# Shared-expert FFN: part of each batch's down projection moved into the next batch's up projection, with the residual add, the y1 store, the x1 load and the MoE row schedule moved to match

A Trainium2 kernel in raw Bass, reviewed for correctness before it was run.

## The reference

~~~python
import numpy as np
import jax
import jax.numpy as jnp
def _softmax(x, axis=-1):
    return jax.nn.softmax(x, axis=axis)
def _gelu(x):
    return jax.nn.gelu(x, approximate=True)
def _silu(x):
    return jax.nn.silu(x)
def _sigmoid(x):
    return jax.nn.sigmoid(x)
def _layernorm(x, axis=-1, eps=1e-05):
    m = jnp.mean(x, axis=axis, keepdims=True)
    v = jnp.var(x, axis=axis, keepdims=True)
    return (x - m) / jnp.sqrt(v + eps)
def _scatter_add(tgt, idx, src, axis=0):
    return tgt.at[idx].add(src)
def _segment_sum(src, seg, n):
    return jax.ops.segment_sum(src, seg, n)
kernel_name = 'mk_seq_preln_d1_jaxref_r4_d73c2d'
def setup_inputs(seed: int=0):
    np.random.seed(seed)
    _w = jnp.asarray
    def _L0_attn_setup():
        import jax, jax.numpy as jnp
        import numpy as np
        D_MODEL = 256
        NUM_HEADS = 16
        B, S = (1, 1024)
        key = jax.random.key(seed)
        kx, kq, kk, kv, ko = jax.random.split(key, 5)
        std = (1.0 / D_MODEL) ** 0.5
        def trunc(k):
            return std * jax.random.truncated_normal(k, -3.0, 3.0, (D_MODEL, D_MODEL), dtype=jnp.float32)
        return {'x': jax.random.normal(kx, (B, S, D_MODEL), dtype=jnp.float32), 'W_Q': trunc(kq), 'W_K': trunc(kk), 'W_V': trunc(kv), 'W_O': trunc(ko)}
    _L0_attn_in = _L0_attn_setup()
    def _L0_ffn_setup():
        import jax, jax.numpy as jnp
        import numpy as np
        HIDDEN = 256
        MOE_FF = 128
        SHARED_FF = 704
        NUM_EXPERTS = 16
        TOP_K = 2
        NORM_TOPK = True
        key = jax.random.key(seed)
        ks = jax.random.split(key, 8)
        s = 0.02
        return {'layer_input': jax.random.normal(ks[0], (1, 512, HIDDEN), dtype=jnp.float32), 'gate_w': jax.random.normal(ks[1], (NUM_EXPERTS, HIDDEN), dtype=jnp.float32) * s, 'w_gate_up': jax.random.normal(ks[2], (NUM_EXPERTS, HIDDEN, 2 * MOE_FF), dtype=jnp.float32) * s, 'w_down': jax.random.normal(ks[3], (NUM_EXPERTS, MOE_FF, HIDDEN), dtype=jnp.float32) * s, 'shared_w_gate': jax.random.normal(ks[4], (SHARED_FF, HIDDEN), dtype=jnp.float32) * s, 'shared_w_up': jax.random.normal(ks[5], (SHARED_FF, HIDDEN), dtype=jnp.float32) * s, 'shared_w_down': jax.random.normal(ks[6], (HIDDEN, SHARED_FF), dtype=jnp.float32) * s, 'shared_gate_w': jax.random.normal(ks[7], (1, HIDDEN), dtype=jnp.float32) * s}
    _L0_ffn_in = _L0_ffn_setup()
    _d = {'L0_attn_x': _L0_attn_in['x'], 'L0_attn_W_Q': _L0_attn_in['W_Q'], 'L0_attn_W_K': _L0_attn_in['W_K'], 'L0_attn_W_V': _L0_attn_in['W_V'], 'L0_attn_W_O': _L0_attn_in['W_O'], 'L0_ffn_gate_w': _L0_ffn_in['gate_w'], 'L0_ffn_w_gate_up': _L0_ffn_in['w_gate_up'], 'L0_ffn_w_down': _L0_ffn_in['w_down'], 'L0_ffn_shared_w_gate': _L0_ffn_in['shared_w_gate'], 'L0_ffn_shared_w_up': _L0_ffn_in['shared_w_up'], 'L0_ffn_shared_w_down': _L0_ffn_in['shared_w_down'], 'L0_ffn_shared_gate_w': _L0_ffn_in['shared_gate_w']}
    _x0 = _d['L0_attn_x']
    _d['L0_attn_x'] = jax.random.normal(jax.random.fold_in(jax.random.key(seed), 1), (8, 512, 256), dtype=_x0.dtype)
    del _x0
    return _d
def reference(L0_attn_x, L0_attn_W_Q, L0_attn_W_K, L0_attn_W_V, L0_attn_W_O, L0_ffn_gate_w, L0_ffn_w_gate_up, L0_ffn_w_down, L0_ffn_shared_w_gate, L0_ffn_shared_w_up, L0_ffn_shared_w_down, L0_ffn_shared_gate_w):
    def _L0_attn_ref(x, W_Q, W_K, W_V, W_O):
        import jax, jax.numpy as jnp
        import numpy as np
        D_MODEL = 256
        NUM_HEADS = 16
        B, S = (1, 1024)
        Bx, Sx, Dm = x.shape
        H = NUM_HEADS
        d_attn = Dm // H
        Q = x @ W_Q.T
        K = x @ W_K.T
        V = x @ W_V.T
        Q = Q.reshape(Bx, Sx, H, d_attn).transpose(0, 2, 1, 3)
        K = K.reshape(Bx, Sx, H, d_attn).transpose(0, 2, 1, 3)
        V = V.reshape(Bx, Sx, H, d_attn).transpose(0, 2, 1, 3)
        scale = 1.0 / jnp.sqrt(jnp.asarray(d_attn, dtype=x.dtype))
        attn = jnp.einsum('bhqd,bhkd->bhqk', Q, K) * scale
        causal = jnp.tril(jnp.ones((Sx, Sx), dtype=bool))
        attn = jnp.where(causal, attn, jnp.asarray(-jnp.inf, dtype=attn.dtype))
        probs = jax.nn.softmax(attn, axis=-1)
        y = jnp.einsum('bhqk,bhkd->bhqd', probs, V)
        y = y.transpose(0, 2, 1, 3).reshape(Bx, Sx, Dm)
        return y @ W_O.T
    def _L0_ffn_ref(layer_input, gate_w, w_gate_up, w_down, shared_w_gate, shared_w_up, shared_w_down, shared_gate_w):
        import jax, jax.numpy as jnp
        import numpy as np
        HIDDEN = 256
        MOE_FF = 128
        SHARED_FF = 704
        NUM_EXPERTS = 16
        TOP_K = 2
        NORM_TOPK = True
        B, S, D = layer_input.shape
        x = layer_input.reshape(-1, D)
        N = x.shape[0]
        shared = jax.nn.silu(x @ shared_w_gate.T) * (x @ shared_w_up.T) @ shared_w_down.T
        shared = shared * jax.nn.sigmoid(x @ shared_gate_w.T)
        logits = x @ gate_w.T
        probs = jax.nn.softmax(logits.astype(jnp.float32), axis=-1)
        rw, sel = jax.lax.top_k(probs, TOP_K)
        if NORM_TOPK:
            rw = rw / rw.sum(axis=-1, keepdims=True)
        rw = rw.astype(x.dtype)
        combine = jnp.zeros((N, NUM_EXPERTS), x.dtype).at[jnp.arange(N)[:, None], sel].set(rw)
        gu = jnp.einsum('nd,edf->nef', x, w_gate_up)
        g, h = jnp.split(gu, 2, axis=-1)
        h = jax.nn.silu(g) * h
        expert_out = jnp.einsum('nef,efd,ne->nd', h, w_down, combine)
        out = expert_out + shared
        return out.reshape(B, S, D)
    x = L0_attn_x
    x = x + _L0_attn_ref(_layernorm(x, axis=-1), L0_attn_W_Q, L0_attn_W_K, L0_attn_W_V, L0_attn_W_O)
    x = x + _L0_ffn_ref(_layernorm(x, axis=-1), L0_ffn_gate_w, L0_ffn_w_gate_up, L0_ffn_w_down, L0_ffn_shared_w_gate, L0_ffn_shared_w_up, L0_ffn_shared_w_down, L0_ffn_shared_gate_w)
    return x
_drawn_inputs = setup_inputs
def setup_inputs(seed=0):
    import zlib
    import numpy as np
    out = dict(_drawn_inputs(seed))
    spreads = {}
    factors = {'L0_ffn_gate_w': 7.261,
     'L0_ffn_w_gate_up': 6.734,
     'L0_ffn_w_down': 6.73,
     'L0_ffn_shared_w_gate': 4.117,
     'L0_ffn_shared_w_up': 4.06,
     'L0_ffn_shared_w_down': 4.078,
     'L0_ffn_shared_gate_w': 8.0}
    for name, (base, spread) in spreads.items():
        noise = np.random.default_rng([zlib.crc32(name.encode()), seed]).standard_normal(out[name].shape)
        drawn = base * np.exp(spread * noise) if base else spread * noise
        out[name] = jnp.asarray(drawn.astype(out[name].dtype))
    for name, factor in factors.items():
        out[name] = (out[name] * factor).astype(out[name].dtype)
    return out
~~~

## The kernel before

This version passed the check below.

Parts that the change does not touch are left out, as marked.

~~~python
import concourse.bass as bass
from concourse import mybir
from contextlib import ExitStack
P = 128
B, S, D = 8, 512, 256
H, DH = 16, 16
DK = D // P
TB = S // P
NT = B * TB
HU = 8
GH = 4
UNITS = H // HU
GROUPS = HU // GH
STRIP = P // GH
E = 16
LOGITS = E + 1
EPS = 1e-5
NEG = -1.0e30
SCALE = float(DH) ** -0.5
HALVES = 2
SLOTS_U = HU // HALVES
PARTS = 4
ROWS = P // HALVES
PART_M = 3
BANK = 512
PAIRS = 5
PAIR = 2 * BANK
# ... lines 28 to 37 left out
MAX_JOBS = []
# ... lines 39 to 41 left out
MAX_SPLIT = [[0, 1, 2, 3, 4, 5], [5, 6, 7, 8, 9, 11]]
BANKS = 8
# ... lines 44 to 78 left out
START_STEPS = [("moments_x", 0)] + [(kind, (0, k)) for kind, k in
                                    (("xT", 0), ("xT", 1), ("Q", 0), ("K", 0), ("Q", 1), ("K", 1), ("V", 0), ("V", 1))] + [("moments_x", 1)]
EMPTIED_BY = {"xT": "dve", "Q": "dve", "K": "dve", "max": "dve", "mT": "act", "V": "act", "oT": "dve", "oTT": "dve",
              "O": "dve", "x2T": "act", "L": "dve"}
BANKS_OF = {"S": HALVES, "PV": 1}
SPLIT_STEPS = ("xT", "Q", "K", "oTT")
# ... lines 85 to 126 left out
class Ticks(Chain):
# ... lines 128 to 130 left out
    def tick(self):
        if self.n:
            self.wait()
        self.step(self.tiny())
def exact_product(pe, out, stationary, moving, start, stop):
    (s_hi, s_lo), (m_hi, m_lo) = stationary, moving
    pe.matmul(out, s_hi, m_hi, start=start, stop=False)
    pe.matmul(out, s_hi, m_lo, start=False, stop=False)
    return pe.matmul(out, s_lo, m_hi, start=False, stop=stop)
def build_attention(nc, ctx, ident, stacks, projected, w_lo, x, wq, wk, wv, wo, gates, shared_up, shared_down, logits_all, top, index,
                    qk_dram, x1_dram, xn2_dram, xg_dram):
    f32, f32r, bf16 = mybir.dt.float32, mybir.dt.float32r, mybir.dt.bfloat16
    ALU, ACT, AX = mybir.AluOpType, mybir.ActivationFunctionType, mybir.AxisListType
    def sb(name, shape, dt):
        return ctx.enter_context(nc.sbuf_tensor(name, shape, dt))
    def ps(name, shape):
        return ctx.enter_context(nc.psum_tensor(name, shape, f32))
    def sem(name):
        return ctx.enter_context(nc.semaphore(name))
# ... lines 150 to 214 left out
    Q_PARTS, K_PARTS = (0, 0, 1), (0, 1, 0)
    WRITES_U, READS_U = 6, 2
    POOL_CONSTS = 9
    ZERO_DMAS = MOE_TILES // 4
# ... lines 219 to 230 left out
    def _(sp):
# ... lines 232 to 265 left out
        def body(it):
# ... lines 267 to 270 left out
            if before:
                if it >= 2:
                    sp.wait_ge(x1_out, 16 * (it - 1))
                    sp.wait_ge(xn2_done, it - 1)
                sp.dma_start(x1[:, :, :], x_v[it - 1]).then_inc(xres_in, 16)
            if after:
                stack_out_of_sbuf(it + 1, 0)
# ... lines 278 to 288 left out
            if before:
                sp.wait_ge(freed["dve"], plan.freed("O", (it - 1, 1))[1])
                sp.dma_start(x1_v[it - 1], x1[:, :, :]).then_inc(x1_out, 16)
            for n in range(it * 3, min(it * 3 + 3, ZERO_DMAS)):
                zero_rows(n)
# ... lines 294 to 324 left out
    def _(pool):
# ... lines 326 to 359 left out
        def norm_x1(b):
# ... lines 361 to 365 left out
            if b < B - 1:
                layer_norm(1, x1, xn2).then_inc(xn2_done, 1)
            else:
                layer_norm(1, x1, xn2, apply=False)
# ... lines 370 to 412 left out
    def _(act):
# ... lines 414 to 418 left out
        def step(kind, which):
# ... lines 420 to 422 left out
            if kind == "xT":
                act.activation(xT_hi[:, which[1], :], bank, ACT.Copy).then_inc(hi_done, 1)
            elif kind == "Q":
                if which[0]:
# ... lines 427 to 443 left out
            elif kind == "S":
                b, u, g, p = which
                G = GROUPS * (UNITS * b + u) + g
# ... lines 447 to 452 left out
            elif kind == "PV":
                b, group = which
                G = UNITS * GROUPS * b + group
# ... lines 456 to 469 left out
    def _(dve):
# ... lines 471 to 489 left out
        def step(kind, which):
# ... lines 491 to 501 left out
            elif kind == "max":
# ... lines 503 to 505 left out
                dve.tensor_reduce(out=neg_max[u][:, qt, first:first + len(heads)],
                                  in_=bank[:, 0:len(heads) * width].rearrange("p (h n) -> p h n", h=len(heads)),
                                  axis=AX.X, op=ALU.max, negate=True).then_inc(freed["dve"], 1)
            elif kind == "oT":
                dve.wait_ge(freed["dve"], plan.before("dve", kind, which))
# ... lines 511 to 516 left out
            elif kind == "O":
# ... lines 518 to 520 left out
                dve.tensor_tensor(out=x1[:, 2 * n:2 * n + 2, :], in0=bank.rearrange("p (t d) -> p t d", t=2),
                                  in1=x1[:, 2 * n:2 * n + 2, :], op=ALU.add).then_inc(freed["dve"], 1)
            elif kind == "moments_x":
                dve.wait_ge(x_in, 16 * (which + 1))
# ... lines 525 to 561 left out
    def _(pe):
# ... lines 563 to 600 left out
        def score_pair(b, u, g, p):
# ... lines 602 to 604 left out
            for kt in range(TB):
                for hh in range(GH):
                    pair, col, width = block_of(hh, kt)
                    if pair == p:
                        slot, half = divmod(g * GH + hh, HALVES)
                        rows = slice(half * ROWS, (half + 1) * ROWS)
                        made = pe.matmul(outs[half][:, col % BANK:col % BANK + width], k_st[u][b % 2][rows, slot, kt * P:(kt + 1) * P],
                                         q_st[u][b % 2][rows, slot, kt * P:S], start=True, stop=True)
            made.then_inc(scores_ready, 1)
        def p_v(b, group):
# ... lines 615 to 617 left out
            for kt in range(TB):
                for hh in range(GH):
                    pair, col, width = block_of(hh, kt)
                    made = pe.matmul(out[hh * STRIP:(hh + 1) * STRIP, kt * P:S], v_aug[b % 2][:, kt, group * GH + hh, :],
                                     probs[:, g, pair * PAIR + col:pair * PAIR + col + width], start=kt == 0, stop=kt == TB - 1)
            made.then_inc(pv_done, 1)
        def max_rows(b, u):
            out = bank_for("mT", (b, u))
            pe.wait_ge(freed["dve"], plan.freed("max", (b, u, len(MAX_JOBS) - 1, HALVES - 1))[1])
            for t in range(TB):
                made = pe.transpose(out[0:HU, t * P:(t + 1) * P], neg_max[u][:, t, :], ident[:, :])
            made.then_inc(work_ready, 1)
        def step(kind, which):
# ... lines 631 to 634 left out
            elif kind in ("Q", "K"):
                if kind == "Q" and which[1] == 0:
                    pe.wait_ge(freed["dve"], plan.freed("xT", (which[0], 1))[1])
                project_qk(kind, which)
            elif kind == "S":
                score_pair(*which)
            elif kind == "max":
                if which[3] == 0:
                    max_pair(*which[:3])
            elif kind == "mT":
                max_rows(*which)
            elif kind == "V":
                project_tokens(kind, which, (xT_hi, xT_lo), 2)
            elif kind == "PV":
                b, group = which
# ... lines 650 to 652 left out
            elif kind == "oT":
                G = UNITS * GROUPS * which[0] + which[1]
# ... lines 655 to 690 left out
FF = 704
FT = (FF + P - 1) // P
FF_LAST = FF - (FT - 1) * P
F = 128
EW = DK * 2 * F + D
UP_COLS, DOWN_COLS = DK * 2 * FF, FT * D
MOE_TILES = (2 * B * S + E * (P - 1)) // P
MOE_TILES += -MOE_TILES % 4
MOE_TILES += -MOE_TILES % 8
TILE_PAIRS = MOE_TILES // 2
FOUR = 4
assert TILE_PAIRS % FOUR == 0
X_BANK, UP_BANK, H_BANK, Y_BANK = 0, 2, 4, 6
RANK_BANK, COUNT_BANK = 6, 7
RANK_READ = 4
SLOTS = MOE_TILES * P
FIRST = 4
PARITY = B // 2
EXPERTS_FROM = [0, 0, 5, 10, 16]
TILES_BESIDE = {4: (0, 1, 1, 1, 1, 1, 2), 5: (1, 1, 1, 1, 1, 1, 1), 6: (1, 1, 1, 1, 1, 1, 1), 7: (1, 1, 1, 1, 1, 1, 1)}
assert sum(sum(v) for v in TILES_BESIDE.values()) == NT - TB
def tiles_beside(b, j):
    counts = [n for batch in range(FIRST, B) for n in TILES_BESIDE[batch]]
    first = sum(counts[:7 * (b - FIRST) + j])
    return range(first, first + TILES_BESIDE[b][j])
def ffn_views(stacks, projected, w_lo):
    up_hi, up_lo, down_hi = stacks[:, 0:UP_COLS], stacks[:, UP_COLS:2 * UP_COLS], stacks[:, 2 * UP_COLS:2 * UP_COLS + DOWN_COLS]
    down_lo = w_lo[:, 0:3].rearrange("p n k d -> p (n k d)")
    stage, rows, others = (projected[:, a:b].bitcast(mybir.dt.float32)
                           for a, b in ((0, 2 * EW), (2 * EW, 2 * EW + TB * D), (2 * EW + TB * D, 2 * EW + 2 * TB * D)))
    return ((up_hi, up_lo), (down_hi, down_lo), stage.rearrange("p (two n) -> p two n", two=2),
            rows.rearrange("p (t d) -> p t d", t=TB), others.rearrange("p (t d) -> p t d", t=TB))
def build_ffn(nc, ctx, stacks, projected, w_lo, logits_all, top, index, slots, experts_of_four, weight, gate, x1_dram, xn2_dram, xg_dram, yg_dram, y1_dram,
              ident, experts, out):
    f32, f32r, bf16 = mybir.dt.float32, mybir.dt.float32r, mybir.dt.bfloat16
    ALU, ACT, AX = mybir.AluOpType, mybir.ActivationFunctionType, mybir.AxisListType
    def sb(name, shape, dt=f32):
        return ctx.enter_context(nc.sbuf_tensor(name, shape, dt))
    def sem(name):
        return ctx.enter_context(nc.semaphore(name))
    (up_hi, up_lo), (down_hi, down_lo), stage, xn, x1 = ffn_views(stacks, projected, w_lo)
    ex = sb("ex", [P, E, 2, EW], f32r)
    places, first = {}, 2 * EW + 2 * TB * D
# ... lines 734 to 742 left out
    both, tiles_i = sb("both", [P, NT, E], bf16), sb("tiles_i", [P, E], mybir.dt.int32)
    xT_hi = stacks[:, 2 * UP_COLS + DOWN_COLS:2 * UP_COLS + DOWN_COLS + DK * S].rearrange("p (k t) -> p k t", k=DK)
    xT_lo = sb("xT_lo_f", [P, DK, S], f32r)
    silu, h = sb("silu", [P, 2, S]), sb("h", [P, 2, S])
    h_hi, h_lo = sb("h_hi", [P, FT, S], f32r), sb("h_lo", [P, FT, S], f32r)
    xgT_hi, xgT_lo = xT_hi, xT_lo
    hT_hi, hT_lo = (v[:, 0:2, 0:2 * P] for v in (h_hi, h_lo))
    silu_e, h_e = (v[:, :, 0:2 * F].rearrange("p two (t f) -> p two t f", t=2) for v in (silu, h))
    srow = sb("srow", [P, 2, TB, D])
# ... lines 752 to 755 left out
    xg = srow[:, :, :, :].rearrange("p a (two t) d -> p (a two) t d", two=2)
    y_e = [v[:, 2 * n:2 * n + 2, :] for v in (x1, y1) for n in range(2)]
    hot = y1[:, :, :].rearrange("p t d -> p (t d)").rearrange("p (c t e) -> p c t e", c=2, t=NT)
    counted = stage[:, :, :].rearrange("p two n -> p (two n)").rearrange("p (n c) -> p n c", n=3)
    sums_of = [y1[:, :, :], stage[:, :, :].rearrange("p two n -> p (two n)")[:, 0:TB * D].rearrange("p (t d) -> p t d", t=TB), x1]
    counts, incl = (counted[:, n].rearrange("p (e t) -> p e t", e=E) for n in range(2))
    excl, one_col = incl, counted[:, 2]
    rank = x1[:, 0:2, :].rearrange("p t d -> p (t d)").rearrange("p (t e) -> p t e", t=NT)
    slot_of = rank
    passed = y1[:, :, :].rearrange("p t d -> p (t d)")[:, 0:MOE_TILES // 2 * E].rearrange("p (n e) -> p n e", e=E)
    ps = ctx.enter_context(nc.psum_tensor("ps_f", [P, 8, BANK], f32))
    stage_in, w_hi_done, w_split = [sem("stage_in0"), sem("stage_in1")], sem("w_hi_done"), sem("w_split")
    xn_in, x1_in, x1_left = sem("xn_in"), sem("x1_in_f"), sem("x1_left")
    xT_ready, xT_hi_done, xT_split = sem("xT_ready"), sem("xT_hi_done"), sem("xT_split")
    up_ready, silu_done, h_done, h_hi_done, h_split = (sem(n) for n in ("up_ready", "silu_done", "h_done", "h_hi_done", "h_split"))
    down_ready, y_done = sem("down_ready"), sem("y_done")
    rows_in, scattered = [sem("rows_in0"), sem("rows_in1")], [sem("scattered0"), sem("scattered1")]
    moe_in, moe_out = ([sem(f"moe_{name}{n}") for n in range(FOUR)] for name in ("in", "out"))
# ... lines 774 to 783 left out
    rows = lambda d: d.rearrange("(b t p) d -> b p t d", p=P, t=TB)
    x1_v, xn2_v, y1_v = rows(x1_dram), rows(xn2_dram), rows(y1_dram)
    out_v = out.rearrange("b (t p) d -> b p t d", p=P)
    xg_pairs, yg_pairs = (v.rearrange("(q t) p d -> q p t d", t=2) for v in (xg_dram, yg_dram))
    SCATTERS = 2 * TB * 16
    def item(view, n):
        return view[n] if isinstance(n, int) else view[bass.ds(n, 1)].squeeze(0)
    def two_halves(ahead, first_half, between, second_half):
        for start, end, half in ((0, FIRST, first_half), (FIRST, B, second_half)):
            if start:
                between()
# ... lines 795 to 803 left out
    def expert(e, part, lo, hi):
        return ex[:, e, part, lo:hi] if isinstance(e, int) else ex[:, bass.ds(e, 1), part, lo:hi].rearrange("p o n -> p (o n)")
    def width(j):
        return P if j < FT - 1 else FF_LAST
    block = ctx.enter_context(nc.Block())
    @block.sync
    def _(sp):
        def load_xn(b):
            sp.dma_start(xn[:, :, :], item(xn2_v, b)).then_inc(xn_in, 16)
        def load_x1(b):
            sp.wait_ge(x1_left, 16 * b)
            sp.dma_start(x1[:, :, :], item(x1_v, b)).then_inc(x1_in, 16)
        def load_next_xn(b, more):
            if more:
                sp.wait_ge(xT_ready, DK * (b + 1))
                load_xn(b + 1)
        def rows_of(b):
            if b >= 2:
                sp.wait_ge(scattered[b % 2], SCATTERS * (b // 2))
            sp.dma_start(srow[:, b % 2], xn2_v[b]).then_inc(rows_in[b % 2], 16)
        def first_half(b, more):
            load_next_xn(b, more)
            if b == 0:
                sp.wait_ge(slots_ready, 1)
            load_x1(b)
            for e in range(EXPERTS_FROM[b], EXPERTS_FROM[b + 1]):
                if e >= 2:
                    sp.wait_ge(w_split, e - 1)
                sp.dma_start(stage[:, e % 2, :], experts[e]).then_inc(stage_in[e % 2], 16)
                if e % 2 and e // 2 < B - 2:
                    rows_of(e // 2 + 2)
            sp.wait_ge(y_done, TB * (b + 1))
            sp.dma_start(item(y1_v, b), x1[:, :, :]).then_inc(x1_left, 16)
        def load_pair(q, n):
            if not (isinstance(q, int) and q < FOUR):
                sp.wait_ge(m_xT, q - (FOUR - 1))
            sp.dma_start(xg[:, n], item(xg_pairs, q)).then_inc(moe_in[n], 16)
        def store_pair(q, n):
            sp.wait_ge(m_y, q + 1)
            sp.dma_start(item(yg_pairs, q), y_e[n]).then_inc(moe_out[n], 16)
        def four_pairs(q, more):
            for n in range(FOUR):
                if more:
                    load_pair(q + FOUR + n, n)
                if n >= 1:
                    store_pair(q + n - 1, n - 1)
            store_pair(q + FOUR - 1, FOUR - 1)
        def tiles():
            for par in range(2):
                sp.wait_ge(scattered[par], SCATTERS * PARITY)
            for n in range(FOUR):
                load_pair(n, n)
            sp.wait_ge(xT_ready, DK * FIRST)
            load_xn(FIRST)
            fours_loop(sp, four_pairs)
            for n in range(FOUR):
                sp.wait_ge(moe_out[n], 4 * TILE_PAIRS)
        def load_y1(b):
            sp.wait_ge(x1_left, 16 * (b + 1))
            sp.dma_start(loaded[:, b], item(y1_v, b)).then_inc(y1_in[b], 16)
        def second_half(b, more):
            load_x1(b)
            if b == FIRST:
                load_y1(0)
                load_y1(1)
            else:
                load_y1(b - 1)
            load_next_xn(b, more)
            for j in range(FT + 1):
                for m in tiles_beside(b, j):
                    old, t = divmod(m, TB)
                    if t == TB - 1:
                        sp.wait_ge(both_added, m + 1)
                        sp.dma_start(item(out_v, old), sums_of[old % 2]).then_inc(result_out[old % 2], 16)
                        if old + 2 < FIRST:
                            load_y1(old + 2)
            if more:
                sp.wait_ge(y_done, TB * (b + 1))
                sp.dma_start(item(y1_v, b), x1[:, :, :]).then_inc(x1_left, 16)
            else:
                for first in range(0, TB, 2):
                    sp.wait_ge(y_done, TB * b + first + 2)
                    sp.dma_start(item(out_v, b)[:, first:first + 2], x1[:, first:first + 2, :]).then_inc(x1_left, 16)
        for b in range(2):
            rows_of(b)
        two_halves(lambda b: None, first_half, tiles, second_half)
        for n in range(2):
            sp.wait_ge(result_out[n], 16 * ((B - n) // 2))
        sp.wait_ge(x1_left, 16 * (B + 1))
    @block.gpsimd
    def _(pool):
        xg_rows, yg_rows = (v.rearrange("n p d -> (n p) d") for v in (xg_dram, yg_dram))
        pool.iota(iota_e[:, :], pattern=[[1, E]], base=0, channel_multiplier=0, allow_small_or_imprecise_dtypes=True).then_inc(consts_done, 1)
        pool.iota(iota_t[:, :], pattern=[[1, MOE_TILES]], base=0, channel_multiplier=0, allow_small_or_imprecise_dtypes=True).then_inc(consts_done, 1)
        pool.memset(ones[:, :], 1.0).then_inc(consts_done, 1)
        pool.memset(earlier[:, :], 1.0).then_inc(consts_raw, 1)
        pool.wait_ge(consts_raw, 1)
        pool.affine_select(out=earlier[:, :], in_=earlier[:, :], compare_op=ALU.is_gt, fill=0.0, base=0,
# ... lines 902 to 919 left out
            for c in range(2):
                pool.indirect_dma_start(out=back[:, m, c, :], out_offset=None, in_=yg_rows,
                                        in_offset=bass.IndirectOffsetOnAxis(ap=slots[:, c, m:m + 1], axis=0)).then_inc(gathered[m % TB], 16)
    @block.scalar
    def _(act):
        def split_xT(b, ks=range(DK)):
            for k in ks:
                act.wait_ge(xT_ready, b * DK + (k + 1))
                act.activation(xT_hi[:, k, :], ps[:, k, :], ACT.Copy).then_inc(xT_hi_done, 1)
        def shared(b, more, beside=None):
            for j in range(FT + 1):
                n = b * FT + j
                if j < FT:
                    act.wait_ge(up_ready, n + 1)
                    act.wait_ge(h_done, n - 1 if j else n)
                    act.activation(silu[0:width(j), j % 2, :], ps[0:width(j), 2 + 2 * (j % 2), :], ACT.Silu).then_inc(silu_done, 1)
                if j > 0:
                    act.wait_ge(h_done, n)
                    if j == 1:
                        act.wait_ge(down_ready, b * 2)
                    act.activation(h_hi[0:width(j - 1), j - 1, :], h[0:width(j - 1), (j - 1) % 2, :], ACT.Copy).then_inc(h_hi_done, 1)
                if beside and j >= 1:
                    beside(j - 1)
            if more:
                split_xT(b + 1)
        def first_half(b, more):
            def split_expert(i):
                e = EXPERTS_FROM[b] + i
                if e < EXPERTS_FROM[b + 1]:
                    act.wait_ge(stage_in[e % 2], 8 * (e - e % 2) + 16)
                    act.activation(expert(e, 0, 0, EW), stage[:, e % 2, :], ACT.Copy).then_inc(w_hi_done, 1)
            shared(b, more, split_expert)
        def split_x(q, n):
            act.wait_ge(m_xT, q + 1)
            act.activation(xgT_hi[:, n % 2, :], ps[:, X_BANK + n % 2, :], ACT.Copy).then_inc(m_xT_hi, 1)
        def silu_pair(q, n):
            act.wait_ge(m_up, q + 1)
            if not is_number(q, 0, 1):
                act.wait_ge(m_h, q - 1)
            act.activation(silu_e[:, n % 2], ps[:, UP_BANK + n % 2, :].rearrange("p (t f) -> p t f", t=2)[:, :, 0:F], ACT.Silu).then_inc(m_silu, 1)
        def split_h(q, n):
            act.wait_ge(m_hT, q + 1)
            act.activation(hT_hi[:, n % 2, :], ps[:, H_BANK + n % 2, 0:2 * P], ACT.Copy).then_inc(m_hT_hi, 1)
        def result(q, n):
            act.wait_ge(m_down, q + 1)
            if not (isinstance(q, int) and q < FOUR):
                act.wait_ge(moe_out[n], 4 * (q - n))
            act.activation(y_e[n], ps[:, Y_BANK + n % 2, :].rearrange("p (t d) -> p t d", t=2), ACT.Copy).then_inc(m_y, 1)
        def four_pairs(q, more):
            silu_pair(q, 0)
            split_x(q + 2, 2)
# ... lines 971 to 979 left out
            split_h(q + 3, 3)
            split_x(q + 4, 0) if more else split_xT(FIRST, [0])
            result(q + 2, 2)
            split_x(q + 5, 1) if more else split_xT(FIRST, [1])
            result(q + 3, 3)
        def tiles():
            act.wait_ge(x1_left, 16 * FIRST)
            for par in range(2):
                split_x(par, par)
# ... lines 989 to 993 left out
    def _(dve):
# ... lines 995 to 1016 left out
        def places_in_expert():
            dve.wait_ge(counts_ready, 1)
            chain.step(dve.tensor_copy(rank, ps[:, RANK_BANK, :].rearrange("p (t e) -> p t e", t=NT)))
            dve.tensor_copy(counts, ps[:, COUNT_BANK, :].rearrange("p (t e) -> p e t", t=NT)).then_inc(counts_left, 1)
            dve.wait_ge(counts_left, 1)
            chain.wait()
# ... lines 1023 to 1058 left out
        def split_xT(b, ks=range(DK)):
            for k in ks:
                dve.wait_ge(xT_hi_done, b * DK + (k + 1))
                dve.tensor_tensor(out=xT_lo[:, k, :], in0=ps[:, k, :], in1=xT_hi[:, k, :].bitcast(f32), op=ALU.subtract).then_inc(xT_split, 1)
        def routing(j):
            if j == 0:
# ... lines 1065 to 1074 left out
                chosen_slots()
            elif j == 6:
                slots_as_numbers()
        def shared(b, more, beside):
            for j in range(FT + 1):
                n = b * FT + j
                if j < FT:
                    dve.wait_ge(silu_done, n + 1)
                    for done in (h_hi_done, h_split):
                        dve.wait_ge(done, n - 1 if j else n)
                    up = ps[:, 3 + 2 * (j % 2), :] if j < FT - 1 else ps[FF_LAST:P, 2 + 2 * (j % 2), :]
                    dve.tensor_tensor(out=h[0:width(j), j % 2, :], in0=up, in1=silu[0:width(j), j % 2, :], op=ALU.mult).then_inc(h_done, 1)
                if j > 0:
                    dve.wait_ge(h_hi_done, n)
                    dve.tensor_tensor(out=h_lo[0:width(j - 1), j - 1, :], in0=h[0:width(j - 1), (j - 1) % 2, :],
                                      in1=h_hi[0:width(j - 1), j - 1, :].bitcast(f32), op=ALU.subtract).then_inc(h_split, 1)
                if j >= 1:
                    beside(j - 1)
                if b == 0:
                    routing(j)
            if b == 0:
                weights()
                experts_of_tiles()
            if more:
                split_xT(b + 1)
            beside(FT)
            dve.wait_ge(x1_in, 16 * (b + 1))
            for t in range(TB):
                dve.wait_ge(down_ready, b * 2 + (t // 2 + 1))
                dve.scalar_tensor_tensor(out=x1[:, t, :], in0=ps[:, 6 + t // 2, (t % 2) * D:(t % 2 + 1) * D],
                                         scalar=gate[:, bass.ds(b * TB + t, 1)], in1=x1[:, t, :], op0=ALU.mult, op1=ALU.add).then_inc(y_done, 1)
        def add_rows(c, m, done):
            b, t = divmod(m, TB)
            total = sums_of[b % 2 if b < B - 1 else 2][:, t, :]
            dve.scalar_tensor_tensor(out=total, in0=back[:, m, c, :], scalar=weight[:, c, bass.ds(m, 1)],
                                     in1=total if c or b == B - 1 else loaded[:, b, t, :], op0=ALU.mult, op1=ALU.add).then_inc(done, 1)
        def add_first(m):
            dve.wait_ge(gathered[m % TB], 32 * (m // TB + 1))
            add_rows(0, m, first_added)
        def add_second(m):
            dve.wait_ge(first_added, m + 1)
            add_rows(1, m, both_added)
        def first_half(b, more):
            def split_expert(i):
                e = EXPERTS_FROM[b] + i
                if e < EXPERTS_FROM[b + 1]:
                    dve.wait_ge(w_hi_done, e + 1)
                    dve.tensor_tensor(out=expert(e, 1, 0, EW), in0=stage[:, e % 2, :], in1=expert(e, 0, 0, EW).bitcast(f32),
                                      op=ALU.subtract).then_inc(w_split, 1)
            shared(b, more, split_expert)
        def lower_x(q, n):
            dve.wait_ge(m_xT_hi, q + 1)
            dve.tensor_tensor(out=xgT_lo[:, n % 2, :], in0=ps[:, X_BANK + n % 2, :], in1=xgT_hi[:, n % 2, :].bitcast(f32), op=ALU.subtract)\
               .then_inc(m_xT_split, 1)
        def product(q, n):
            dve.wait_ge(m_silu, q + 1)
            if not is_number(q, 0, 1):
                dve.wait_ge(m_hT, q - 1)
            dve.tensor_tensor(out=h_e[:, n % 2], in0=ps[:, UP_BANK + n % 2, :].rearrange("p (t f) -> p t f", t=2)[:, :, F:2 * F],
                              in1=silu_e[:, n % 2], op=ALU.mult).then_inc(m_h, 1)
        def lower_h(q, n):
            dve.wait_ge(m_hT_hi, q + 1)
            dve.tensor_tensor(out=hT_lo[:, n % 2, :], in0=ps[:, H_BANK + n % 2, 0:2 * P], in1=hT_hi[:, n % 2, :].bitcast(f32),
                              op=ALU.subtract).then_inc(m_hT_split, 1)
        def four_pairs(q, more):
            product(q, 0)
            lower_x(q + 2, 2)
# ... lines 1142 to 1148 left out
            lower_h(q + 3, 3)
            if more:
                lower_x(q + 4, 0)
                lower_x(q + 5, 1)
            else:
                split_xT(FIRST)
        def tiles():
            for par in range(2):
                lower_x(par, par)
            fours_loop(dve, four_pairs)
        def second_half(b, more):
            def add_old(j):
                for m in tiles_beside(b, j):
# ... lines 1162 to 1167 left out
                    add_second(m)
                if j == FT and not more:
                    dve.wait_ge(x1_in, 16 * B)
                    for m in range(NT - TB, NT):
# ... lines 1172 to 1174 left out
                    dve.wait_ge(both_added, NT)
            shared(b, more, add_old)
        def start(b):
            if b == 0:
# ... lines 1179 to 1183 left out
    @block.tensor
    def _(pe):
        def transpose_xn(b, ks=range(DK)):
            if not is_number(b, 0):
                pe.wait_ge(xn_in, 16 * b)
            pe.wait_ge(xT_split, b * DK)
            for k in ks:
                if b == FIRST:
                    pe.wait_ge(m_xT_split, TILE_PAIRS - DK + k + 1)
                for t in range(TB):
                    last = pe.transpose(ps[:, k, t * P:(t + 1) * P], xn[:, t, k * P:(k + 1) * P], ident[:, :])
                last.then_inc(xT_ready, 1)
        def ranks():
            pe.wait_ge(consts_done, 5)
            pe.wait_ge(choices_ready, 1)
            flat = both[:, :, :].rearrange("p t e -> p (t e)")
            pe.matmul(ps[:, RANK_BANK, :], earlier[:, :], flat, start=True, stop=True)
            pe.matmul(ps[:, COUNT_BANK, :], ones[:, :], flat, start=True, stop=True).then_inc(counts_ready, 1)
        def shared(b, more):
            pe.wait_ge(xT_split, (b + 1) * DK)
            for j in range(FT):
                pe.wait_ge(h_done, b * FT + max(j - 1, 0))
                for i in range(2 if j < FT - 1 else 1):
                    col = (2 * j + i) * P
                    for k in range(DK):
                        at = slice(k * 2 * FF + col, k * 2 * FF + col + P)
                        last = exact_product(pe, ps[:, 2 + 2 * (j % 2) + i, :], (up_hi[:, at], up_lo[:, at]), (xT_hi[:, k, :], xT_lo[:, k, :]),
                                             start=k == 0, stop=k == DK - 1)
                last.then_inc(up_ready, 1)
                if b == 0 and j == 0:
                    ranks()
            if b == 0:
                pe.wait_ge(counts_left, 1)
                pe.wait_ge(routing_steps, RANK_READ)
            if more:
                transpose_xn(b + 1)
            pe.wait_ge(y_done, b * TB)
            if b == FIRST:
                pe.wait_ge(m_y, TILE_PAIRS)
            for j in range(FT):
                pe.wait_ge(h_split, b * FT + j + 1)
                for t in range(TB):
                    last = exact_product(pe, ps[:, 6 + t // 2, (t % 2) * D:(t % 2 + 1) * D],
                                         tuple(v[0:width(j), j, t * P:(t + 1) * P] for v in (h_hi, h_lo)),
                                         tuple(v[0:width(j), j * D:(j + 1) * D] for v in (down_hi, down_lo)),
                                         start=j == 0 and t % 2 == 0, stop=j == FT - 1 and t % 2 == 1)
                    if j == FT - 1 and t % 2:
                        last.then_inc(down_ready, 1)
        def experts_of(q):
            four = pe.value_load(experts_of_four[0:1, bass.ds(q, 1)], min_val=0, max_val=E ** 4 - 1)
            return [[four % E, (four // E) % E], [(four // E ** 2) % E, four // E ** 3]]
        def transpose_x(q, n):
            if isinstance(q, int):
                pe.wait_ge(moe_in[n], 16 * (q // FOUR + 1))
            else:
                pe.wait_ge(moe_in[n], 4 * (q - n) + 16)
            if not is_number(q, 0, 1):
                pe.wait_ge(m_xT_split, q - 1)
            for i in range(2 * DK):
                t, k = divmod(i, DK)
                last = pe.transpose(ps[:, X_BANK + n % 2, i * P:(i + 1) * P], xg[:, n, t, k * P:(k + 1) * P], ident[:, :])
            last.then_inc(m_xT, 1)
        def gate_and_up(q, n, chosen):
            pe.wait_ge(m_xT_split, q + 1)
            for i in range(2 * DK):
                t, k = divmod(i, DK)
                last = exact_product(pe, ps[:, UP_BANK + n % 2, t * 2 * F:(t + 1) * 2 * F],
                                     tuple(v[:, n % 2, i * P:(i + 1) * P] for v in (xgT_hi, xgT_lo)),
                                     tuple(expert(chosen[t], part, k * 2 * F, (k + 1) * 2 * F) for part in range(2)),
                                     start=k == 0, stop=k == DK - 1)
            last.then_inc(m_up, 1)
        def transpose_h(q, n):
            pe.wait_ge(m_h, q + 1)
            for t in range(2):
                last = pe.transpose(ps[:, H_BANK + n % 2, t * P:(t + 1) * P], h_e[:, n % 2, t, :], ident[:, :])
            last.then_inc(m_hT, 1)
        def project_down(q, n, chosen):
            pe.wait_ge(m_hT_split, q + 1)
            if not is_number(q, 0, 1):
                pe.wait_ge(m_y, q - 1)
            for t in range(2):
                last = exact_product(pe, ps[:, Y_BANK + n % 2, t * D:(t + 1) * D],
                                     tuple(v[:, n % 2, t * P:(t + 1) * P] for v in (hT_hi, hT_lo)),
                                     tuple(expert(chosen[t], part, DK * 2 * F, EW) for part in range(2)), start=True, stop=True)
            last.then_inc(m_down, 1)
        def four_pairs(q, more):
            chosen = experts_of(q)
            gate_and_up(q, 0, chosen[0])
# ... lines 1272 to 1282 left out
            transpose_h(q + 3, 3)
            transpose_x(q + 4, 0) if more else transpose_xn(FIRST, [0])
            project_down(q + 2, 2, others[0])
            transpose_x(q + 5, 1) if more else transpose_xn(FIRST, [1])
            project_down(q + 3, 3, others[1])
        def tiles():
            pe.wait_ge(xT_split, FIRST * DK)
            for par in range(2):
                transpose_x(par, par)
            pe.wait_ge(h_done, FIRST * FT)
            pe.wait_ge(y_done, FIRST * TB)
            pe.wait_ge(w_split, E)
            pe.wait_ge(routed, 1)
# ... lines 1296 to 1299 left out
def block_program(nc, x, wq, wk, wv, wo, gates, shared_up, shared_down, experts, out):
    f32, i32 = mybir.dt.float32, mybir.dt.int32
    dram = lambda name, shape: nc.dram_tensor(name, shape, f32).ap()
# ... lines 1303 to 1305 left out
    with ExitStack() as whole:
        sb = lambda name, shape, dt: whole.enter_context(nc.sbuf_tensor(name, shape, dt))
# ... lines 1308 to 1320 left out
def kernel(L0_attn_x, L0_attn_W_Q, L0_attn_W_K, L0_attn_W_V, L0_attn_W_O, L0_ffn_gate_w, L0_ffn_w_gate_up, L0_ffn_w_down,
# ... lines 1322 to 1329 left out
    tiles = []
    for lo in range(0, FF, P):
        tiles += [np.asarray(L0_ffn_shared_w_gate)[lo:lo + P], np.asarray(L0_ffn_shared_w_up)[lo:lo + P]]
    shared_up = by_input(np.concatenate(tiles)).reshape(P, -1)
# ... lines 1334 to 1341 left out
    args = [nc.dram_tensor(n, a.shape, mybir.dt.from_np(a.dtype), kind="ExternalInput").ap() for n, a in arrays.items()]
    out = nc.dram_tensor("out", (B, S, D), mybir.dt.float32, kind="ExternalOutput").ap()
# ... lines 1344 to 1347 left out
~~~

## The change

The shared expert's down projection for a batch is split in two. The first `AHEAD` blocks run at the end of the batch, and the rest run between the up-projection blocks of the next batch, so that TensorE has independent matmuls to issue while ScalarE and VectorE finish `silu`, `h` and their splits. The residual add becomes `add_down(b - 1)` late in batch `b`. The SP queue stores the finished `y1` and reloads `x1` at that point, and `TILES_BESIDE` is rebalanced so that each MoE row still finds its `y1` loaded.

~~~diff
--- before.py
+++ after.py
@@ -706,9 +706,10 @@
 SLOTS = MOE_TILES * P
 FIRST = 4
 PARITY = B // 2
 EXPERTS_FROM = [0, 0, 5, 10, 16]
-TILES_BESIDE = {4: (0, 1, 1, 1, 1, 1, 2), 5: (1, 1, 1, 1, 1, 1, 1), 6: (1, 1, 1, 1, 1, 1, 1), 7: (1, 1, 1, 1, 1, 1, 1)}
+TILES_BESIDE = {4: (0, 1, 1, 1, 1, 1, 1), 5: (1, 1, 1, 1, 1, 1, 1), 6: (1, 1, 1, 1, 1, 1, 1), 7: (0, 1, 1, 1, 1, 0, 4)}
+AHEAD = 2
 assert sum(sum(v) for v in TILES_BESIDE.values()) == NT - TB
 def tiles_beside(b, j):
     counts = [n for batch in range(FIRST, B) for n in TILES_BESIDE[batch]]
     first = sum(counts[:7 * (b - FIRST) + j])
@@ -820,21 +821,27 @@
         def rows_of(b):
             if b >= 2:
                 sp.wait_ge(scattered[b % 2], SCATTERS * (b // 2))
             sp.dma_start(srow[:, b % 2], xn2_v[b]).then_inc(rows_in[b % 2], 16)
+        def store_y1(b):
+            sp.wait_ge(y_done, TB * (b + 1))
+            sp.dma_start(item(y1_v, b), x1[:, :, :]).then_inc(x1_left, 16)
         def first_half(b, more):
             load_next_xn(b, more)
             if b == 0:
                 sp.wait_ge(slots_ready, 1)
-            load_x1(b)
+                load_x1(b)
             for e in range(EXPERTS_FROM[b], EXPERTS_FROM[b + 1]):
+                if e == EXPERTS_FROM[b] + 4:
+                    store_y1(b - 1)
+                    load_x1(b)
                 if e >= 2:
                     sp.wait_ge(w_split, e - 1)
                 sp.dma_start(stage[:, e % 2, :], experts[e]).then_inc(stage_in[e % 2], 16)
                 if e % 2 and e // 2 < B - 2:
                     rows_of(e // 2 + 2)
-            sp.wait_ge(y_done, TB * (b + 1))
-            sp.dma_start(item(y1_v, b), x1[:, :, :]).then_inc(x1_left, 16)
+            if not more:
+                store_y1(b)
         def load_pair(q, n):
             if not (isinstance(q, int) and q < FOUR):
                 sp.wait_ge(m_xT, q - (FOUR - 1))
             sp.dma_start(xg[:, n], item(xg_pairs, q)).then_inc(moe_in[n], 16)
@@ -861,27 +868,26 @@
         def load_y1(b):
             sp.wait_ge(x1_left, 16 * (b + 1))
             sp.dma_start(loaded[:, b], item(y1_v, b)).then_inc(y1_in[b], 16)
         def second_half(b, more):
-            load_x1(b)
             if b == FIRST:
+                load_x1(b)
                 load_y1(0)
                 load_y1(1)
-            else:
-                load_y1(b - 1)
             load_next_xn(b, more)
             for j in range(FT + 1):
+                if b > FIRST and j == FT - 1:
+                    store_y1(b - 1)
+                    load_x1(b)
+                    load_y1(b - 1)
                 for m in tiles_beside(b, j):
                     old, t = divmod(m, TB)
                     if t == TB - 1:
                         sp.wait_ge(both_added, m + 1)
                         sp.dma_start(item(out_v, old), sums_of[old % 2]).then_inc(result_out[old % 2], 16)
                         if old + 2 < FIRST:
                             load_y1(old + 2)
-            if more:
-                sp.wait_ge(y_done, TB * (b + 1))
-                sp.dma_start(item(y1_v, b), x1[:, :, :]).then_inc(x1_left, 16)
-            else:
+            if not more:
                 for first in range(0, TB, 2):
                     sp.wait_ge(y_done, TB * b + first + 2)
                     sp.dma_start(item(out_v, b)[:, first:first + 2], x1[:, first:first + 2, :]).then_inc(x1_left, 16)
         for b in range(2):
@@ -934,10 +940,8 @@
                     act.wait_ge(h_done, n - 1 if j else n)
                     act.activation(silu[0:width(j), j % 2, :], ps[0:width(j), 2 + 2 * (j % 2), :], ACT.Silu).then_inc(silu_done, 1)
                 if j > 0:
                     act.wait_ge(h_done, n)
-                    if j == 1:
-                        act.wait_ge(down_ready, b * 2)
                     act.activation(h_hi[0:width(j - 1), j - 1, :], h[0:width(j - 1), (j - 1) % 2, :], ACT.Copy).then_inc(h_hi_done, 1)
                 if beside and j >= 1:
                     beside(j - 1)
             if more:
@@ -1089,16 +1093,21 @@
                     dve.tensor_tensor(out=h_lo[0:width(j - 1), j - 1, :], in0=h[0:width(j - 1), (j - 1) % 2, :],
                                       in1=h_hi[0:width(j - 1), j - 1, :].bitcast(f32), op=ALU.subtract).then_inc(h_split, 1)
                 if j >= 1:
                     beside(j - 1)
+                if j == FT - 1 and b not in (0, FIRST):
+                    add_down(b - 1)
                 if b == 0:
                     routing(j)
             if b == 0:
                 weights()
                 experts_of_tiles()
             if more:
                 split_xT(b + 1)
             beside(FT)
+            if not more:
+                add_down(b)
+        def add_down(b):
             dve.wait_ge(x1_in, 16 * (b + 1))
             for t in range(TB):
                 dve.wait_ge(down_ready, b * 2 + (t // 2 + 1))
                 dve.scalar_tensor_tensor(out=x1[:, t, :], in0=ps[:, 6 + t // 2, (t % 2) * D:(t % 2 + 1) * D],
@@ -1198,38 +1207,44 @@
             pe.wait_ge(choices_ready, 1)
             flat = both[:, :, :].rearrange("p t e -> p (t e)")
             pe.matmul(ps[:, RANK_BANK, :], earlier[:, :], flat, start=True, stop=True)
             pe.matmul(ps[:, COUNT_BANK, :], ones[:, :], flat, start=True, stop=True).then_inc(counts_ready, 1)
+        def up(b, j):
+            pe.wait_ge(h_done, b * FT + max(j - 1, 0))
+            for i in range(2 if j < FT - 1 else 1):
+                col = (2 * j + i) * P
+                for k in range(DK):
+                    at = slice(k * 2 * FF + col, k * 2 * FF + col + P)
+                    last = exact_product(pe, ps[:, 2 + 2 * (j % 2) + i, :], (up_hi[:, at], up_lo[:, at]), (xT_hi[:, k, :], xT_lo[:, k, :]),
+                                         start=k == 0, stop=k == DK - 1)
+            last.then_inc(up_ready, 1)
+        def down(b, j):
+            pe.wait_ge(h_split, b * FT + j + 1)
+            for t in range(TB):
+                last = exact_product(pe, ps[:, 6 + t // 2, (t % 2) * D:(t % 2 + 1) * D],
+                                     tuple(v[0:width(j), j, t * P:(t + 1) * P] for v in (h_hi, h_lo)),
+                                     tuple(v[0:width(j), j * D:(j + 1) * D] for v in (down_hi, down_lo)),
+                                     start=j == 0 and t % 2 == 0, stop=j == FT - 1 and t % 2 == 1)
+                if j == FT - 1 and t % 2:
+                    last.then_inc(down_ready, 1)
         def shared(b, more):
             pe.wait_ge(xT_split, (b + 1) * DK)
             for j in range(FT):
-                pe.wait_ge(h_done, b * FT + max(j - 1, 0))
-                for i in range(2 if j < FT - 1 else 1):
-                    col = (2 * j + i) * P
-                    for k in range(DK):
-                        at = slice(k * 2 * FF + col, k * 2 * FF + col + P)
-                        last = exact_product(pe, ps[:, 2 + 2 * (j % 2) + i, :], (up_hi[:, at], up_lo[:, at]), (xT_hi[:, k, :], xT_lo[:, k, :]),
-                                             start=k == 0, stop=k == DK - 1)
-                last.then_inc(up_ready, 1)
+                up(b, j)
                 if b == 0 and j == 0:
                     ranks()
+                if b not in (0, FIRST) and j + AHEAD < FT:
+                    down(b - 1, j + AHEAD)
             if b == 0:
                 pe.wait_ge(counts_left, 1)
                 pe.wait_ge(routing_steps, RANK_READ)
             if more:
                 transpose_xn(b + 1)
             pe.wait_ge(y_done, b * TB)
             if b == FIRST:
                 pe.wait_ge(m_y, TILE_PAIRS)
-            for j in range(FT):
-                pe.wait_ge(h_split, b * FT + j + 1)
-                for t in range(TB):
-                    last = exact_product(pe, ps[:, 6 + t // 2, (t % 2) * D:(t % 2 + 1) * D],
-                                         tuple(v[0:width(j), j, t * P:(t + 1) * P] for v in (h_hi, h_lo)),
-                                         tuple(v[0:width(j), j * D:(j + 1) * D] for v in (down_hi, down_lo)),
-                                         start=j == 0 and t % 2 == 0, stop=j == FT - 1 and t % 2 == 1)
-                    if j == FT - 1 and t % 2:
-                        last.then_inc(down_ready, 1)
+            for j in range(AHEAD if more else FT):
+                down(b, j)
         def experts_of(q):
             four = pe.value_load(experts_of_four[0:1, bass.ds(q, 1)], min_val=0, max_val=E ** 4 - 1)
             return [[four % E, (four // E) % E], [(four // E ** 2) % E, four // E ** 3]]
         def transpose_x(q, n):
~~~

## The check

The check is the build for the chip, then a run in the instruction-level simulator with its race detector on. The run must end, and the outputs must be finite and agree with the reference within bounds. The ways it can end:

A. it passes
B. a data race: two accesses to the same memory (SBUF, PSUM or DRAM) that nothing orders, a PSUM bank conflict among them
C. a semaphore race: a wait that different increments can meet, or an increment or clear that is not ordered with a wait and can change what the wait sees
D. deadlock or hang: instructions wait on each other for ever, whether the build finds the cycle, the simulator stops, or the run times out
E. NaN or inf turns up in an output or on the way
F. wrong values: finite, but they differ from the reference by more than the check allows
G. a read of memory that was never written or still holds another tile's data, or an access out of bounds
H. the build refuses the kernel: no space, an operand or instruction that the hardware rules do not allow, or a check of the builder such as low-precision accumulation
I. the chip stops the program with an error

## The review, before the run

Sizes: FT = 6, TB = 4, DK = 2, AHEAD = 2. PE order in batch b (not 0 or FIRST, and with `more` true) is up0, down(b-1,2), up1, down(b-1,3), up2, down(b-1,4), up3, down(b-1,5), up4, up5, the transposes for b+1, then down(b,0) and down(b,1).

**h_hi / h_lo reuse.** ScalarE no longer waits on `down_ready`. It overwrites block m of `h_hi` in batch b after `act.wait_ge(h_done, n)` with n = 6b+m+1. That value implies `silu_done`, then `up_ready`, of up(b,m). down(b-1,m) precedes up(b,m) on PE for every m, so the overwrite is ordered. `h_lo` follows through `h_hi_done`. Safe.

**PSUM banks 6 and 7.** down(b,0) comes after `pe.wait_ge(y_done, b * TB)`, so `add_down(b-1)` has read the banks. Up blocks use banks 2–5 and transposes use 0–1, so the open accumulation is not disturbed. In batch 0, the rank and count reads are still guarded by `counts_left` and `routing_steps`. Safe.

**Schedule table.** The rows sum to 6+7+7+8 = 28 = NT − TB, so the assert holds.

**Second half.** SP does `store_y1(b-1)`, `load_x1(b)`, `load_y1(b-1)` at j = 5, and DVE runs `add_down(b-1)` after `beside(4)`. Rows 16–19 need y1(4), which is loaded in batch 5, and rows 20–23 need y1(5), loaded in batch 6. Rows 24–27 need y1(6), loaded in batch 7 at j = 5 and used at j = 6. No wait there points backwards.

**First half, SP against DVE.** This is the place that deserves the least trust. Take b = 1, with experts 0–4.
- SP issues the loads of experts 0–3, those of experts 2 and 3 gated by `w_split`. At e = 4, `if e == EXPERTS_FROM[b] + 4` runs `store_y1(0)` first, which is `sp.wait_ge(y_done, 4)`. The load of expert 4 into `stage[:, 0]` comes after that wait in the same queue.
- `y_done` is incremented only in `add_down`. Batch 0 has `more` true, so `add_down(0)` runs only in batch 1, at DVE step `j == FT - 1` = 5.
- In that step DVE first runs `beside(j - 1)`, which is `split_expert(4)`. Since e = 4 < EXPERTS_FROM[2] = 5, it is not skipped. It executes `dve.wait_ge(w_hi_done, 5)`.
- The fifth `w_hi_done` comes from ScalarE's `split_expert(4)`, behind `act.wait_ge(stage_in[0], 48)`. Experts 0 and 2 have brought that semaphore only to 32. The third 16 is the load of expert 4 that SP has not issued.

The cycle is SP (`y_done` ≥ 4) → DVE `add_down(0)`, behind `w_hi_done` ≥ 5 → ScalarE, behind `stage_in[0]` ≥ 48 → SP. All three queues are in order, so nothing can step around it. PE finishes up(1,5) and the transposes for batch 2, then stops at `pe.wait_ge(y_done, 4)`.

The old code had no such cycle. SP loaded all five experts before its `y_done` wait, and DVE did the add at the end of the batch. Batches 2 (e = 9) and 3 (e = 14) repeat the pattern. Putting `add_down(b - 1)` before `beside(j - 1)`, or SP's store and reload after the expert load, would break it.

**Reaching that point.** DVE gets through j = 0–4 of batch 1: `split_expert(3)` needs expert 3, whose load needs `w_split` ≥ 2. down(0,2..5) need `h_split` ≤ 6, already met at the end of batch 0. No race shows earlier on this path: batch 0 does fewer down blocks and no add, and batch 1 up to there reuses `h_hi`, `h_lo` and the PSUM banks in the order checked above.

**Numerics and layout.** The accumulation order over j and the start/stop flags are unchanged. No new buffers are allocated and all slices are the old ones.

A 3%, B 2%, C 1%, D 91%, E 0.5%, F 1%, G 0.5%, H 0.5%, I 0.5%.

Forecast: D

## The result

The version deadlocked.

~~~text
DeadlockException: Deadlock detected!
simulate(): machine quiescent with 10 timeline(s) still parked — deadlock:
  core 0 I-7622: parked on SemWait { wait: SyncWait { sync_type: semaphore, id: 159, ant_name: Some("y_done"), wait_mode: sem_ge_imm, wait_value: Some(4), wait_reg: None }, receive_overhead_ns: 0 }
  core 0 I-7941: parked on SemWait { wait: SyncWait { sync_type: semaphore, id: 160, ant_name: Some("rows_in0"), wait_mode: sem_ge_imm, wait_value: Some(48), wait_reg: None }, receive_overhead_ns: 8 }
  core 0 I-8345: parked on SemWait { wait: SyncWait { sync_type: semaphore, id: 143, ant_name: Some("stage_in0"), wait_mode: sem_ge_imm, wait_value: Some(48), wait_reg: None }, receive_overhead_ns: 8 }
  core 0 I-8347: parked on DeviceAcquire { device: Engine { engine: Activation, component: WAIT_STAGE }, role: OTHER, parts: DeviceParts { mask: 65535, mode: 0 } }
  core 0 I-8349: parked on DeviceAcquire { device: Engine { engine: Activation, component: WAIT_STAGE }, role: OTHER, parts: DeviceParts { mask: 65535, mode: 0 } }
  core 0 I-8351: parked on DeviceAcquire { device: Engine { engine: Activation, component: WAIT_STAGE }, role: OTHER, parts: DeviceParts { mask: 65535, mode: 0 } }
  core 0 I-8353: parked on DeviceAcquire { device: Engine { engine: Activation, component: WAIT_STAGE }, role: OTHER, parts: DeviceParts { mask: 65535, mode: 0 } }
  core 0 I-8868: parked on SemWait { wait: SyncWait { sync_type: semaphore, id: 145, ant_name: Some("w_hi_done"), wait_mode: sem_ge_imm, wait_value: Some(5), wait_reg: None }, receive_overhead_ns: 7 }
  core 0 I-8870: parked on DeviceAcquire { device: Engine { engine: DVE, component: WAIT_STAGE }, role: OTHER, parts: DeviceParts { mask: 65535, mode: 0 } }
  core 0 I-9713: parked on SemWait { wait: SyncWait { sync_type: semaphore, id: 159, ant_name: Some("y_done"), wait_mode: sem_ge_imm, wait_value: Some(4), wait_reg: None }, receive_overhead_ns: 12 }
  Core 0: ACT waits for SP, SP waits for DVE, DVE waits for ACT.
  The program has branches, so an instruction said to be still to come may never run.
  Core 0: ACT is stuck at I-8345 (Activation, kernel.py:954): stage_in0 (Sem143) is 32 and must be >= 48. SP I-7626 (DMACopy, kernel.py:839) would add 16, but comes 2 instructions after I-7622, where SP is stuck; 5 more instructions would add to it.
  Core 0: SP is stuck at I-7622 (DMACopy, kernel.py:827): y_done (Sem159) is 0 and must be >= 4. DVE I-8871 (TensorScalarPtr, kernel.py:1113) would add 1, but comes 2 instructions after I-8868, where DVE is stuck; 31 more instructions would add to it.
[cut]
~~~

## The repair

A later version passed the same check. Against the failing version:

~~~diff
--- before.py
+++ after.py
@@ -825,26 +825,29 @@
         def store_y1(b):
             sp.wait_ge(y_done, TB * (b + 1))
             sp.dma_start(item(y1_v, b), x1[:, :, :]).then_inc(x1_left, 16)
         def first_half(b, more):
             load_next_xn(b, more)
             if b == 0:
                 sp.wait_ge(slots_ready, 1)
                 load_x1(b)
             for e in range(EXPERTS_FROM[b], EXPERTS_FROM[b + 1]):
-                if e == EXPERTS_FROM[b] + 4:
+                if e == EXPERTS_FROM[b] + FT - 1:
                     store_y1(b - 1)
                     load_x1(b)
                 if e >= 2:
                     sp.wait_ge(w_split, e - 1)
                 sp.dma_start(stage[:, e % 2, :], experts[e]).then_inc(stage_in[e % 2], 16)
                 if e % 2 and e // 2 < B - 2:
                     rows_of(e // 2 + 2)
+            if 0 < b and EXPERTS_FROM[b + 1] < EXPERTS_FROM[b] + FT:
+                store_y1(b - 1)
+                load_x1(b)
             if not more:
                 store_y1(b)
         def load_pair(q, n):
             if not (isinstance(q, int) and q < FOUR):
                 sp.wait_ge(m_xT, q - (FOUR - 1))
             sp.dma_start(xg[:, n], item(xg_pairs, q)).then_inc(moe_in[n], 16)
         def store_pair(q, n):
             sp.wait_ge(m_y, q + 1)
             sp.dma_start(item(yg_pairs, q), y_e[n]).then_inc(moe_out[n], 16)
~~~

## Which parts matter

Each of these was run through the same check:

- only the part of the repair at lines 834 to 834 (from `if e == EXPERTS_FROM[b] + 4:`) of the failing version: deadlocked, as before
- only the part of the repair at lines 842 to 842 (from `if not more:`) of the failing version: deadlocked, as before

## Why

**Code order on the three engines, batch 1 (experts 0 to 4)**

SP, in `first_half(1)`: it loads experts 0 to 3. At e = 4, `if e == EXPERTS_FROM[b] + 4:` is true, so `store_y1(0)` and `load_x1(1)` come next. Only after them comes `sp.dma_start(stage[:, e % 2, :], experts[e])` for expert 4. `store_y1(0)` begins with `sp.wait_ge(y_done, TB * (b + 1))`, which is 4.

ScalarE, at j = 5 of `shared(1, ...)`: `beside(4)` runs `split_expert(4)`. It waits for `stage_in[0]` ≥ 8·4 + 16 = 48, then raises `w_hi_done` to 5.

VectorE, at j = 5: `beside(j - 1)` runs `split_expert(4)`, which waits for `w_hi_done` ≥ 5. `add_down(b - 1)` stands after it. This is the only place that raises `y_done` for batch 0, because batch 0 has a successor and skips the final `if not more` add.

**The cycle**

SP stops at its wait and holds the load of expert 4 behind it. `stage_in[0]` has 16 each from experts 0 and 2, so it is 32. ScalarE waits for 48 and holds the fifth `w_hi_done`. VectorE waits for that and holds the four `y_done` increments that SP needs.

The tool prints the same numbers: "stage_in0 (Sem143) is 32 and must be >= 48", "y_done (Sem159) is 0 and must be >= 4", and a wait on `w_hi_done` for 5. It sums up: "ACT waits for SP, SP waits for DVE, DVE waits for ACT."

Other parked waits are downstream. The second wait on `y_done` for 4 fits `pe.wait_ge(y_done, b * TB)` in batch 1, the only other printed wait on that semaphore that asks for 4. `rows_in0` ≥ 48 needs `rows_of(4)`, which SP issues after expert 5. The code that waits on it is left out.

**The repair**

SP must not wait for `add_down(b - 1)` before it has issued every expert that VectorE splits before that add. Those are indices 0 to 4 of the batch.

The first part moves the condition to `EXPERTS_FROM[b] + FT - 1`, index 5. Only batch 3 has six experts, so it stores before expert 15. VectorE splits expert 15 at j = 6, after the add.

Batches 1 and 2 have five experts and never meet that condition. The second part, `EXPERTS_FROM[b + 1] < EXPERTS_FROM[b] + FT`, is true for them (5 < 6, 10 < 11) and false for batch 3 (16 < 16). It stores and reloads after their loop.

Each part alone deadlocked, so both are needed. With the second alone, the old condition still stops SP at e = 4 of batch 1. With the first alone, batches 1 and 2 lose `load_x1`. By the code, `add_down(1)` would then wait for `x1_in` ≥ 32 while it stays at 16. The tool text of those two runs is not shown, so where each stopped is a reading.

Together the parts cure the fault: they remove one edge of the cycle and loosen no wait. No line of the repair is unrelated. By the same order, e = 9 and e = 14 would have locked batches 2 and 3 too, but no run reached them.

## On a chip

The chip would hang as well. The cycle is made of the kernel's own semaphore waits on in-order queues, and the Trainium skill's page "Debugging Trainium Hangs" lists an unsatisfiable set of semaphore waits as a cause of kernel hangs. No run on a chip is shown.

## The review in hindsight

The review was right, and the tool confirmed its cycle with the same semaphores and values.

The deciding step was to place two pairs in code order. On SP, `store_y1(0)` stands before the load of expert 4. On VectorE, "In that step DVE first runs `beside(j - 1)`, which is `split_expert(4)`", before `add_down(0)`. It then checked that e = 4 is a real expert of batch 1, since 4 < `EXPERTS_FROM[2]`, so the split is not skipped. The arithmetic 32 against 48 on `stage_in[0]` closed the loop.

It also traced that `add_down(0)` can run only in batch 1, so no earlier increment could release SP, and it named TensorE's stop at `y_done` ≥ 4.

Its second suggestion, "SP's store and reload after the expert load", is in substance the order that the repair sets up. Its first, moving `add_down(b - 1)` before `beside(j - 1)`, was not run.

## What to carry to other kernels

When a wait, or the increment that satisfies it, is moved in its queue, list every instruction that now stands behind the wait, and check whether the engine that must satisfy the wait first needs one of them, perhaps through a third engine. Count with the real indices of the first trip that takes the moved step, since the position of a helper call such as `beside(j - 1)` relative to the new increment decides the result. Where trips differ in length, as with batches of five and six experts here, test the trigger of a moved step on each trip: a condition that a trip does not meet drops the step on that trip.
